# A change to a kernel

A Trainium2 kernel in raw Bass. Each change is traced through the code before it is run; then its result is given, and at the end why.

## The inputs

From the reference program:

~~~python
kernel_name = 'mk_metaformer_d1_conv_nchw256_r2_97c587'
~~~

The reference program's inputs, by name, type and shape:

~~~text
x: float32 [8, 128, 32, 32]
L0_conv_wq: float32 [256, 128, 1, 1]
L0_conv_wk: float32 [256, 128, 3, 3]
L0_conv_wv: float32 [256, 128, 3, 3]
L0_conv_mix: float32 [8, 8]
L0_conv_wo: float32 [256, 256, 1, 1]
L0_conv_bo: float32 [256]
L0_ffn_Wr: float32 [128, 8]
L0_ffn_br: float32 [8]
L0_ffn_ln_g: float32 [8, 128]
L0_ffn_ln_b: float32 [8, 128]
L0_ffn_W1: float32 [8, 128, 512]
L0_ffn_b1: float32 [8, 512]
L0_ffn_W2: float32 [8, 512, 128]
L0_ffn_b2: float32 [8, 128]
~~~

## The kernel

This version passes the check below. Parts that the changes do not touch are left out, as marked.

~~~python
import numpy as np
import concourse.bass as bass
from concourse import mybir
from contextlib import ExitStack
B, C, IMG = 8, 128, 32
TOK = IMG * IMG
HEADS, DH = 8, 32
INNER = HEADS * DH
TAPS = 9
PAD = IMG + 2
EXP, HID = 8, 512
SCALE = DH ** -0.5
P = 128
NB = 512
QC = 4
QT = TOK // QC
KC = TOK // P
UNITS = HEADS * QC
MROW = 3 * DH
VW = INNER + 2
HK = HID // P
TILES = B * TOK // NB
LO = 32
def wait(eng, sem, count):
    if isinstance(count, int) and count <= 0:
        return
    eng.wait_ge(sem, count)
def build(nc, x, wq, wk, wv, mix, wo, bo, wr, br, ln_g, ln_b, w1, b1, w2, b2,
          pos2, rot_cos, rot_sin, rank, out):
    f32, f32r = mybir.dt.float32, mybir.dt.float32r
    ALU, ACT, AX = mybir.AluOpType, mybir.ActivationFunctionType, mybir.AxisListType.X
    x_d = x.rearrange("b c h w -> b c (h w)")
    out_d = out.rearrange("b c h w -> b c (h w)")
    mid_d = nc.dram_tensor("mid", (B, C, TOK), f32, kind="Internal").ap()
    def f(ap):
        return ap.bitcast(f32)
    def bc(ap, shape):
        return ap.to_broadcast(shape)
    ctx = ExitStack()
    with ctx:
        attn = ExitStack()
        def sem(name):
            return ctx.enter_context(nc.semaphore(name))
        def keep(name, shape, dt):
            return ctx.enter_context(nc.sbuf_tensor(name, shape, dt))
        def a_sb(name, shape, dt):
            return attn.enter_context(nc.sbuf_tensor(name, shape, dt))
        PV = [ctx.enter_context(nc.psum_tensor(f"PV{i}", [P, NB], f32)) for i in range(2)]
        ST = [ctx.enter_context(nc.psum_tensor(f"ST{i}", [P, 2 * NB], f32)) for i in range(2)]
        MX = ctx.enter_context(nc.psum_tensor("MX", [P, 2 * NB], f32))
        def conv_bank(g):
            return ST[g % 4 // 2][:, g % 2 * NB:(g % 2 + 1) * NB]
# ... lines 53 to 71 left out
        vl = a_sb("vl", [P, KC, INNER], f32r)
        acc = a_sb("acc", [P, KC, INNER], f32)
        cos_sb = a_sb("cos_sb", [P, TOK], f32)
        sin_sb = a_sb("sin_sb", [P, TOK], f32)
# ... lines 76 to 83 left out
        eg = a_sb("eg", [P, NB], f32)
        mix_row = a_sb("mix_row", [1, HEADS * HEADS], f32)
        mix_sb = a_sb("mix_sb", [P, HEADS * HEADS], f32)
        bo_sb = a_sb("bo_sb", [P, 2], f32)
        nbo = a_sb("nbo", [P, 1], f32)
        raw = src[:, :, :, :].rearrange("p a b c -> p (a b c)")
        RAWC = C * TAPS
# ... lines 91 to 146 left out
        H = [ST[k // 2][:, k % 2 * NB:(k % 2 + 1) * NB] for k in range(HK)]
        Y, WB = PV[0][:, :], PV[1][:, :]
# ... lines 149 to 179 left out
        s_vhi = sem("s_vhi")
        s_vlo = sem("s_vlo")
        s_mx = sem("s_mx")
        s_red = sem("s_red")
# ... lines 184 to 191 left out
        s_acc = sem("s_acc")
        s_tr = sem("s_tr")
        s_ohi = sem("s_ohi")
        s_olo = sem("s_olo")
        s_wo = sem("s_wo")
        s_eg = sem("s_eg")
        s_gch = sem("s_gch")
        s_gate = sem("s_gate")
        s_xg = sem("s_xg")
        s_mid = sem("s_mid")
# ... lines 202 to 228 left out
        t_hh = sem("t_hh")
        t_hh1 = sem("t_hh1")
        t_hl = sem("t_hl")
        t_bc = sem("t_bc")
        t_wb = sem("t_wb")
        t_y = sem("t_y")
        t_yd = sem("t_yd")
        t_ya = sem("t_ya")
        t_out = [sem(f"t_out{i}") for i in range(2)]
        NLINK_R = 12
        def par_of(k):
            k %= 2 * QC
            return k // QC, k % QC, k % 2
        block = ctx.enter_context(nc.Block())
        @block.sync
        def _(sp):
            for w, d in enumerate((wk, wv)):
                for oc in range(2):
                    sp.dma_start(raw_c[w][oc], d.rearrange("o c y x -> o (c y x)")[oc * P:(oc + 1) * P, :]).then_inc(s_wload, 16)
            sp.dma_start(xt[:, :], x_d[0, :, :]).then_inc(s_xt, 16)
            for oc in range(2):
                sp.dma_start(raw_q[oc], wq.rearrange("o c y x -> o (c y x)")[oc * P:(oc + 1) * P, :]).then_inc(s_wload, 16)
                sp.dma_start(raw_o[oc], wo.rearrange("o c y x -> o (c y x)")[oc * P:(oc + 1) * P, :]).then_inc(s_wload, 16)
            sp.dma_start(pos_sb[:, :], pos2).then_inc(s_tload, 16)
            sp.dma_start(cos_sb[:, :], rot_cos).then_inc(s_tload, 16)
            sp.dma_start(sin_sb[:, :], rot_sin).then_inc(s_tload, 16)
            sp.dma_start(mix_row[:, :], mix.rearrange("h g -> (h g)").rearrange("(a n) -> a n", a=1)).then_inc(s_tload, 16)
            sp.dma_start(bo_sb[:, :], bo.rearrange("(a p) -> p a", p=P), allow_slow_non_contiguous=True).then_inc(s_tload, 16)
            def stacks(b, h):
                par, c, r = h % 2, h // 4, h % 4 * DH
                if h == 0:
                    wait(sp, s_rlo, b * 8 + 6)
                wait(sp, s_st, b * 64 + 8 * h - 8)
                for row, part in enumerate((2, 3, 2)):
                    sp.dma_start(f(kst[par][row * DH:(row + 1) * DH, :]), src[r:r + DH, part, c, :]).then_inc(s_stk[par], 16)
                for row, part in enumerate((0, 0, 1)):
                    sp.dma_start(f(qst[par][row * DH:(row + 1) * DH, :]), src[r:r + DH, part, c, :]).then_inc(s_stk[par], 16)
            def store_mid(b, done):
                for hf in range(2):
                    wait(sp, s_gate, done + hf)
                    sp.dma_start(mid_d[b, :, hf * NB:(hf + 1) * NB], xg[:, hf * NB:(hf + 1) * NB]).then_inc(s_mid, 16)
            def batch(b):
                nxt = 1 if isinstance(b, int) else (b + 1) % B
                ready = 1 if isinstance(b, int) else sp.snap(b + 1)
                x_next = x_d[nxt, :, :] if isinstance(b, int) else x_d[sp.snap(nxt), :, :]
                wait(sp, s_xin, ready)
                sp.dma_start(xt[:, :], x_next).then_inc(s_xt, 16)
                if not isinstance(b, int):
                    store_mid(b - 1, sp.snap(b * 2 - 1))
                    wait(sp, s_mid, sp.snap(b * 32))
                sp.dma_start(xg[:, :], x_d[b, :, :]).then_inc(s_xg, 16)
                for h in range(HEADS):
                    stacks(b, h)
            batch(0)
            with sp.Fori(1, B) as b:
                batch(b)
            store_mid(B - 1, 2 * B - 1)
            wait(sp, s_gate, 2 * B)
            sp.dma_start(vec_row[:, 0, :], ln_g).then_inc(t_vec, 16)
            sp.dma_start(vec_row[:, 1, :], ln_b).then_inc(t_vec, 16)
            sp.dma_start(b1_row[:, :], b1.rearrange("e (k p) -> (e k) p", p=P)).then_inc(t_vec, 16)
            sp.dma_start(b2_sb[:, :], b2).then_inc(t_vec, 16)
            sp.dma_start(wr_sb[:, :], wr).then_inc(t_vec, 16)
            sp.dma_start(br_row[:, :], br.rearrange("(a n) -> a n", a=1)).then_inc(t_vec, 16)
            sp.dma_start(rank_row[:, :], rank).then_inc(t_vec, 16)
            sp.dma_start(w1raw[:, :, :], w1.rearrange("e d h -> d e h")).then_inc(t_load, 16)
            sp.dma_start(w2raw, w2.rearrange("e (k p) d -> p e k d", p=P)).then_inc(t_load, 16)
            wait(sp, s_mid, 32 * B)
            def load_tile(it, par):
                sp.dma_start(xm[par][:, :], mid_d[it, :, par * NB:(par + 1) * NB]).then_inc(t_xm[par], 16)
            def store_tile(it, par, added):
                wait(sp, t_ya, added)
                sp.dma_start(out_d[it, :, par * NB:(par + 1) * NB], ya[par][:, :]).then_inc(t_out[par], 16)
            load_tile(0, 0)
            load_tile(0, 1)
            with sp.Fori(0, B - 1) as it:
                added = [sp.snap(it * 16 + 2 + EXP * (par + 1)) for par in range(2)]
                begun = [sp.snap(it * 2 + par + 1) for par in range(2)]
                for par in range(2):
                    store_tile(it, par, added[par])
                    wait(sp, t_yi, begun[par])
                    load_tile(it + 1, par)
            for par in range(2):
                store_tile(B - 1, par, (B - 1) * 16 + 2 + EXP * (par + 1))
            for par in range(2):
                sp.wait_ge(t_out[par], 16 + 16 * B)
        @block.gpsimd
        def _(pool):
            nc.gpsimd.memset(ident[:, :], 0.0).then_inc(s_const, 1)
            pool.wait_ge(s_const, 1)
            nc.gpsimd.affine_select(out=ident[:, :], in_=ident[:, :], compare_op=ALU.not_equal, fill=1.0,
                                    base=0, pattern=[[-1, P]], channel_multiplier=1).then_inc(s_const, 1)
            nc.gpsimd.memset(mean_w[:, :], 1.0 / C).then_inc(s_const, 1)
            nc.gpsimd.memset(mean_c[:, :], 1.0 / C).then_inc(s_const, 1)
            nc.gpsimd.memset(ones_row[:, :], 1.0).then_inc(s_const, 1)
            nc.gpsimd.memset(f(xh[:, :]), 0.0).then_inc(s_const, 1)
            nc.gpsimd.memset(f(xl[:, :]), 0.0).then_inc(s_const, 1)
            nc.gpsimd.memset(f(mcol[:, :, :, :]), 0.0).then_inc(s_const, 1)
            nc.gpsimd.memset(f(vh[:, :, INNER:VW]), 1.0).then_inc(s_const, 1)
            nc.gpsimd.memset(tmp[:, :, :], 0.0).then_inc(s_acc, 2)
            def add(n, k, p):
                ic = k % QC * 2 + p
                wait(pool, s_nrm, 2 * n + p + 3)
                wait(pool, s_acc, 2 * n + p + 2)
                nc.gpsimd.tensor_tensor(acc[:, ic, :], acc[:, ic, :], tmp[:, p, :], ALU.add).then_inc(s_acc, 1)
            def rotate(b, g):
                a, s = rot_a[g % 2], rot_s[g % 2]
                wait(pool, s_rf, b * 8 + g + 1)
                nc.gpsimd.tensor_tensor(s, s, sin_sb[:, g % 2 * NB:(g % 2 + 1) * NB], ALU.mult).then_inc(s_rot, 1)
                wait(pool, s_rot, b * 8 + g + 1)
                nc.gpsimd.tensor_tensor(a, a, s, ALU.add).then_inc(s_rr, 1)
            with pool.Fori(0, B) as b:
                for g in range(8):
                    rotate(b, g)
                with pool.Fori(0, HEADS // 2) as hp:
                    for k in range(2 * QC):
                        for p in range(2):
                            add(b * UNITS + hp * 8 + k, k, p)
            wait(pool, s_gate, 2 * B)
            nc.gpsimd.memset(sel32[:, :, :], 0.0).then_inc(t_cst, 1)
            pool.wait_ge(t_cst, 1)
            for i in range(2):
                nc.gpsimd.affine_select(out=sel32[:, :, :], in_=sel32[:, :, :], compare_op=ALU.not_equal, fill=1.0,
                                        base=-LO * i, pattern=[[-1, EXP], [0, P]], channel_multiplier=1).then_inc(t_cst, 1)
                pool.wait_ge(t_cst, 2 + i)
            nc.gpsimd.memset(e_const[:, :], float(np.e)).then_inc(t_cst, 1)
            for i in range(2):
                nc.gpsimd.memset(f(wst[i][:, :]), 0.0).then_inc(t_cst, 1)
            for i in range(2):
                nc.gpsimd.memset(ya[i][:, :], 0.0).then_inc(t_out[i], 16)
            nc.gpsimd.memset(ty[0][:, :], 0.0).then_inc(t_ya, 2)
            def square1(t):
                wait(pool, t_c1, t + 1)
                nc.gpsimd.tensor_tensor(fs[:, :], fc[:, :], fc[:, :], ALU.mult).then_inc(t_q1, 1)
            def square2(t):
                wait(pool, t_c2, t + 1)
                nc.gpsimd.tensor_tensor(fs[:, :], fc[:, :], fc[:, :], ALU.mult).then_inc(t_q2, 1)
            def exp_logits(t):
                wait(pool, t_d, t + 1)
                flat = r_d[:, :, :].rearrange("p a e -> p (a e)")
                nc.gpsimd.tensor_tensor(r_e[:, :, :].rearrange("p a e -> p (a e)"),
                                        e_const[:, 0:1].to_broadcast([P, R4 * EXP]), flat, ALU.pow).then_inc(t_ex, 1)
# ... lines 371 to 389 left out
            tile(B - 1, 0, True)
            tile(B - 1, 1, False)
        setup = []
        for w in range(2):
# ... lines 394 to 403 left out
        SB = 4
        @block.tensor
        def _(pe):
            def mm(o, w, m, start, stop):
                return nc.tensor.matmul(o, w, m, start=start, stop=stop)
            def split3(o, wh, wl, mh, ml, start, stop):
                mm(o, wh, ml, start, False)
                mm(o, wl, mh, False, False)
                return mm(o, wh, mh, False, stop)
            pe.wait_ge(s_const, 9)
            pe.wait_ge(s_ones, 2)
# ... lines 415 to 421 left out
            pe.wait_ge(s_tload, 16 * 5)
            mm(PV[0][:, 0:HEADS * HEADS], ones_row[:, :], mix_row[:, :], True, True).then_inc(s_mixp, 1)
            def prepare(n, k):
                if not isinstance(n, int) or n > 0:
                    if k < 6:
                        wait(pe, s_red, n * 2 * UNITS + 2 * k - 11)
# ... lines 428 to 450 left out
            def prepared(n, k):
                if k in (2, 3):
                    wait(pe, s_cent, n * 2 + k - 1)
                if k == 4:
                    wait(pe, s_rsq, n * 10 + 1)
                if k == 5:
                    wait(pe, s_xn, n * 3 + 1)
            img = [t[:, :].rearrange("p (y x) -> p y x", x=PAD) for t in (xh, xl)]
            def conv(b, g, taps=None):
                kind, c, hf = g // 4, g % 4 // 2, g % 2
                if g == 0:
                    wait(pe, s_xin, b + 1)
                if g >= 4 and (taps is None or taps[0] == 0):
                    wait(pe, s_rf, b * 8 + g - 3)
                o = conv_bank(g).rearrange("p (y x) -> p y x", x=IMG)
                every = [4] if kind == 0 else list(range(TAPS))
                for t in taps or every:
                    dy, dx = t // 3, t % 3
                    m = [i[:, hf * 16 + dy:hf * 16 + dy + 16, dx:dx + IMG] for i in img]
                    if kind == 0:
                        w = [s[:, c * P:(c + 1) * P] for s in (wqh, wql)]
                    else:
                        w = [s[:, kind - 1, t, c * P:(c + 1) * P] for s in (wch, wcl)]
                    last = split3(o, w[0], w[1], m[0], m[1], t == every[0], t == every[-1])
                if t == every[-1]:
                    last.then_inc(s_cv, 1)
            def out_transpose(n, hf):
                if hf == 0:
                    wait(pe, s_acc, (n + 1) * 2 * UNITS + 2)
                for c in range(2):
                    if hf == 1:
                        wait(pe, s_olo, n * 4 + c + 1)
                    for j in range(4):
                        last = nc.tensor.transpose(PV[c][:, j * P:(j + 1) * P],
                                                   acc[:, 4 * hf + j, c * P:(c + 1) * P], ident[:, :])
                    last.then_inc(s_tr, 1)
            def out_project(n, hf):
                wait(pe, s_olo, n * 4 + 2 * hf + 2)
                if hf == 1:
                    wait(pe, s_gate, n * 2 + 1)
                for o in range(2):
                    for c in range(2):
                        cols = slice(o * P, (o + 1) * P)
                        last = split3(MX[:, o * NB:(o + 1) * NB], woh[:, c, cols], wol[:, c, cols],
                                      oh[:, c, :], ol[:, c, :], c == 0, c == 1)
                last.then_inc(s_wo, 1)
            def v_transpose(b, g):
                wait(pe, s_vt, b * 4 + g + 1)
                if g >= 2:
                    wait(pe, s_vlo, b * 4 + g - 1)
                for j in range(4):
                    last = nc.tensor.transpose(PV[g % 2][:, j * P:(j + 1) * P], vt[g % 2][:, j * P:(j + 1) * P], ident[:, :])
                last.then_inc(s_vT, 1)
            def max_scores(n, k, p, head=None):
                st, q, _ = par_of(k)
                if p == 0:
                    wait(pe, s_mrow, n)
                    if q == 0:
                        wait(pe, s_stk[st], head)
                else:
                    wait(pe, s_red, 2 * n + 1)
                for i in range(2):
                    last = mm(MX[:, i * NB:(i + 1) * NB], qst[st][0:MROW, q * QT + p * P:q * QT + (p + 1) * P],
                              kst[st][0:MROW, i * NB:(i + 1) * NB], True, True)
                last.then_inc(s_mx, 1)
            def max_row(n, k):
                wait(pe, s_red, 2 * n + 2)
                for p in range(2):
                    last = mm(MX[:, p * P:(p + 1) * P], mcol[:, k % 2, p, :], negid[:, :], True, True)
                last.then_inc(s_mt, 1)
            def scores(n, k, p):
                st, q, _ = par_of(k)
                if p == 0:
                    wait(pe, s_mrow, n + 1)
                wait(pe, s_ex, 2 * n + p - 1)
                for j in range(4):
                    jc = 4 * p + j
                    last = mm(ST[p][:, j * QT:(j + 1) * QT], kst[st][:, jc * P:(jc + 1) * P],
                              qst[st][:, q * QT:(q + 1) * QT], True, True)
                last.then_inc(s_st, 1)
            def values(n, k, p, jcs):
                e = k % 2
                for jc in jcs:
                    if jc == 0:
                        wait(pe, s_nrm, 2 * n + p + 1)
                    if p == 0 and jc % 4 == 0:
                        wait(pe, s_lo, 2 * n + jc // 4 + 1)
                    hi, lo = (t[:, e, jc, p * P:(p + 1) * P] for t in (Eh, El))
                    mm(PV[p][:, 0:VW], lo, vh[:, jc, :], jc == 0, False)
                    mm(PV[p][:, 0:INNER], hi, vl[:, jc, :], False, False)
                    last = mm(PV[p][:, 0:VW], hi, vh[:, jc, :], False, jc == KC - 1)
                if KC - 1 in jcs:
                    last.then_inc(s_pv, 1)
            def pair(n0, stk_next, last=False, b=None):
                for k in range(2 * QC):
                    n = n0 + k
                    head = stk_next[(k + 2) // QC] if (k + 2) % QC == 0 else None
                    for p in range(2):
                        values(n, k, p, range(0, 2))
                        if p == 0 and not (last and k == 7):
                            max_row(n + 1, k + 1)
                        if last and p == 1:
                            if 2 <= k <= 6:
                                prepare(b + 1, k)
                        values(n, k, p, range(2, 4))
                        if not (last and k == 7):
                            scores(n + 1, k + 1, p)
                        if not (last and k >= 6):
                            if last and p == 1:
                                prepared(b + 1, k)
                            max_scores(n + 2, k + 2, p, head)
                        values(n, k, p, range(4, KC))
            def batch(b):
                prev = None if isinstance(b, int) else b - 1
                n = b * UNITS
                for g in range(5):
                    conv(b, g)
                if prev is not None:
                    out_transpose(prev, 0)
                conv(b, 5)
                if prev is not None:
                    out_project(prev, 0)
                    out_transpose(prev, 1)
                conv(b, 6)
                if prev is not None:
                    out_project(prev, 1)
                conv(b, 7)
                conv(b, 8)
                max_scores(n, 0, 0, b * 384 + 96)
                conv(b, 9)
                v_transpose(b, 0)
                max_scores(n, 0, 1)
                conv(b, 10)
                v_transpose(b, 1)
                max_row(n, 0)
                conv(b, 11, range(0, 5))
                max_scores(n + 1, 1, 0)
                scores(n, 0, 0)
                conv(b, 11, range(5, TAPS))
                v_transpose(b, 2)
                max_scores(n + 1, 1, 1)
                v_transpose(b, 3)
                wait(pe, s_vlo, b * 4 + 4)
                scores(n, 0, 1)
                with pe.Fori(0, HEADS // 2 - 1) as hp:
                    pair(n + hp * 8, [None, b * 384 + hp * 96 + 96, b * 384 + hp * 96 + 192])
                pair(n + UNITS - 8, [None, b * 384 + 384, None], True, b)
            pe.wait_ge(s_negid, 1)
            for k in range(2, 7):
                prepare(0, k)
            batch(0)
            with pe.Fori(1, B) as b:
                batch(b)
            for hf in range(2):
                out_transpose(B - 1, hf)
                out_project(B - 1, hf)
            pe.wait_ge(s_gate, 2 * B)
            pe.wait_ge(t_vec, 16 * 7)
            for i in range(2):
                nc.tensor.transpose(PV[0][:, i * EXP:(i + 1) * EXP], vec_row[:, i, :], ident[0:EXP, 0:EXP])
            nc.tensor.transpose(PV[0][:, 32:64], b1_row[:, :], ident[0:EXP * HK, 0:EXP * HK])
            mm(PV[0][:, 64:64 + EXP], ones_row[:, :], br_row[:, :], True, True)
            mm(PV[0][:, 80:80 + EXP], ones_row[:, :], rank_row[:, :], True, True).then_inc(t_col, 1)
            pe.wait_ge(t_load, 32)
            pe.wait_ge(t_colv, 1)
            for e in range(EXP):
                for k in range(HK):
                    c = e * HK + k
                    last = mm(PV[1][:, c:c + 1], w1raw[:, e, k * P:(k + 1) * P], vec_col[:, 1, e:e + 1], True, True)
            last.then_inc(t_lnb, 1)
            def mean1(it, par):
                wait(pe, t_xm[par], (it + 1) * 16)
                wait(pe, t_whl, it * 2 + par)
                mm(PR, mean_w[:, :], xm[par][:, :], True, True).then_inc(t_m1, 1)
            def token_mean(signal):
                for j in range(R4):
                    last = mm(PR[:, 2 * j:2 * j + 2], fs[:, j * P:(j + 1) * P], mean_c[:, :], True, True)
                last.then_inc(signal, 1)
            def token_spread(signal):
                for j in range(R4):
                    last = mm(PR[:, j * P:(j + 1) * P], frs[:, 1, j:j + 1].to_broadcast([P, P]), ident[:, :], True, True)
                last.then_inc(signal, 1)
            def var1(t):
                wait(pe, t_q1, t + 1)
                token_mean(t_v1)
            def spread1(t):
                wait(pe, t_r1, t + 1)
                token_spread(t_b1)
            def mean2(t):
                wait(pe, t_a, t + 1)
                wait(pe, t_yi, t)
                for j in range(R4):
                    mm(LG[:, j * EXP:(j + 1) * EXP], fa[:, j * P:(j + 1) * P], wr_sb[:, :], True, True)
                mm(PR, mean_w[:, :], fa[:, :], True, True).then_inc(t_m2, 1)
            def var2(t):
                wait(pe, t_q2, t + 1)
                token_mean(t_v2)
            def spread2(t):
                wait(pe, t_r2, t + 1)
                token_spread(t_b2n)
            def route_transpose(t):
                wait(pe, t_w, t + 1)
                wait(pe, t_xn, t + 1)
                for j in range(R4):
                    last = nc.tensor.transpose(PR[0:EXP, j * P:(j + 1) * P], r_w[:, j, :], ident[:, :])
                last.then_inc(t_wT, 1)
            def bias2(t):
                wait(pe, t_w32, (t + 1) * 2)
                mm(B2, b2_sb[:, :], wt32[:, :], True, True).then_inc(t_b2, 1)
            def hidden(s, e, par):
                for k in range(HK):
                    wait(pe, t_gl, 4 * s - 3 + k)
                    cols = slice(k * P, (k + 1) * P)
                    split3(H[k], w1h[:, e, cols], w1l[:, e, cols], xnh[par][:, :], xnl[par][:, :], True, True).then_inc(t_h, 1)
            def spread(t, s, e, par):
                wait(pe, t_wb, s)
                if e == 0:
                    wait(pe, t_whl, t + 1)
                mm(WB, sel[:, e, :], wst[par][:, :], True, True).then_inc(t_bc, 1)
            def project(s, e):
                i = e % 2
                wait(pe, t_yd, s + 1)
                for k in range(HK):
                    if k % 2 == 0:
                        wait(pe, t_hl, 2 * s + k // 2 + 1)
                    last = split3(Y, w2h[:, e, k, :], w2l[:, e, k, :], hh[:, i, k, :], hl[:, i, k, :], k == 0, k == HK - 1)
                last.then_inc(t_y, 1)
# ... lines 678 to 722 left out
            tile(B - 1, 0, True)
            tile(B - 1, 1, False)
        @block.scalar
        def _(act):
            def copy(o, i, func=ACT.Copy, **kw):
                return nc.scalar.activation(o, i, func, **kw)
# ... lines 729 to 733 left out
            def square(n):
                wait(act, s_cent, 2 * n + 2)
                copy(ln_s, ln_x, ACT.Square).then_inc(s_sq, 1)
            def input_hi(n):
                wait(act, s_xn, 3 * n + 3)
                inner = xh[:, :].rearrange("p (y x) -> p y x", x=PAD)[:, 1:IMG + 1, 1:IMG + 1]
                copy(inner, ln_x.rearrange("p (y x) -> p y x", x=IMG)).then_inc(s_xhi, 1)
            def rot_hi(b, g):
                kind, c, hf = g // 4, g % 4 // 2, g % 2
                wait(act, s_rr, b * 8 + g + 1)
                copy(src[:, 2 * kind, c, hf * NB:(hf + 1) * NB].bitcast(f32r), rot_a[g % 2]).then_inc(s_rhi, 1)
            def out_hi(n, hf):
                for c in range(2):
                    wait(act, s_tr, n * 4 + 2 * hf + c + 1)
                    if hf == 1:
                        wait(act, s_wo, n * 2 + 1)
                    copy(oh[:, c, :], PV[c][:, :]).then_inc(s_ohi, 1)
            def gate_exp(n, hf):
                wait(act, s_wo, n * 2 + hf + 1)
                if hf == 1:
                    wait(act, s_gate, n * 2 + 1)
                copy(eg[:, :], MX[:, NB:2 * NB], ACT.Exp, bias=nbo[:, 0:1], scale=-1.0).then_inc(s_eg, 1)
            def v_copy(b, g):
                wait(act, s_cv, b * 12 + 8 + g + 1)
                if g >= 2:
                    wait(act, s_vT, b * 4 + g - 1)
                copy(vt[g % 2][:, :], conv_bank(g)).then_inc(s_vt, 1)
            def v_hi(b, g):
                c, hf = g // 2, g % 2
                wait(act, s_vT, b * 4 + g + 1)
                copy(vh[:, 4 * hf:4 * hf + 4, c * P:(c + 1) * P],
                     PV[g % 2][:, :].rearrange("p (j o) -> p j o", o=P)).then_inc(s_vhi, 1)
            def row_copy(n, k):
                st, q, _ = par_of(k)
                wait(act, s_mt, n + 1)
                copy(qst[st][MROW:MROW + 1, q * QT:(q + 1) * QT], MX[MROW:MROW + 1, 0:QT]).then_inc(s_mrow, 1)
            def exps(n, k, p):
                wait(act, s_st, 2 * n + p + 1)
                copy(Eh[:, k % 2, 4 * p:4 * p + 4, :].rearrange("p a b -> p (a b)"), ST[p][:, :], ACT.Exp, scale=SCALE)
                wait(act, s_lo, 2 * n + p - 1)
                copy(E32[:, p, :], ST[p][:, :], ACT.Exp, scale=SCALE).then_inc(s_ex, 1)
            def pair(n0, last=False, b=None):
                for k in range(2 * QC):
                    if not (last and k == 7):
                        row_copy(n0 + k + 1, k + 1)
                        for p in range(2):
                            exps(n0 + k + 1, k + 1, p)
                        if last and k == 3:
                            square(b + 1)
                    else:
                        input_hi(b + 1)
            def batch(b):
                prev = None if isinstance(b, int) else b - 1
                for g in range(5):
                    rot_hi(b, g)
                if prev is not None:
                    out_hi(prev, 0)
                rot_hi(b, 5)
                if prev is not None:
                    gate_exp(prev, 0)
                    out_hi(prev, 1)
                rot_hi(b, 6)
                if prev is not None:
                    gate_exp(prev, 1)
                rot_hi(b, 7)
                v_copy(b, 0)
                v_copy(b, 1)
                v_hi(b, 0)
                v_copy(b, 2)
                v_hi(b, 1)
                row_copy(b * UNITS, 0)
                exps(b * UNITS, 0, 0)
                v_copy(b, 3)
                v_hi(b, 2)
                v_hi(b, 3)
                exps(b * UNITS, 0, 1)
                with act.Fori(0, HEADS // 2 - 1) as hp:
                    pair(b * UNITS + hp * 8)
                pair(b * UNITS + UNITS - 8, True, b)
            act.wait_ge(s_mix, 2)
            square(0)
            input_hi(0)
            batch(0)
            with act.Fori(1, B) as b:
                batch(b)
            for hf in range(2):
                out_hi(B - 1, hf)
                gate_exp(B - 1, hf)
            act.wait_ge(s_gate, 2 * B)
            act.wait_ge(t_cst, 3)
            copy(sel[:, :, :], sel32[:, :, :]).then_inc(t_sel, 1)
            act.wait_ge(t_load, 32)
            copy(w2h[:, :, :, :], w2raw).then_inc(t_whi, 1)
            act.wait_ge(t_scale, 1)
            copy(w1h[:, :, :], w1raw[:, :, :]).then_inc(t_whi, 1)
            def input_hi2(t, par):
                wait(act, t_xn, t + 1)
                copy(xnh[par][:, :], fc[:, :]).then_inc(t_xnh, 1)
            def route_copy(t, par):
                wait(act, t_wT, t + 1)
                copy(wst[par][0:EXP, :], PR[0:EXP, :]).then_inc(t_w32, 1)
                copy(wt32[:, :], PR[0:EXP, :]).then_inc(t_w32, 1)
            def gelus(s, e):
                i = e % 2
                for k in range(HK):
                    wait(act, t_h, 4 * s + k + 1)
                    copy(h32[:, i, k, :], H[k], ACT.Gelu, bias=b1_col[:, e * HK + k:e * HK + k + 1]).then_inc(t_gl, 1)
                    if k == 2:
                        wait(act, t_gl, 4 * s + 2)
                        copy(hh[:, i, 0:2, :].rearrange("p a b -> p (a b)"),
                             h32[:, i, 0:2, :].rearrange("p a b -> p (a b)")).then_inc(t_hh, 1)
            def spread_copy(s, e):
                wait(act, t_bc, s + 1)
                wait(act, t_yd, s)
                copy(wb[e % 2][:, :], WB).then_inc(t_wb, 1)
            def tile(it, par, more):
                t = it * 2 + par
                for e in range(EXP):
                    s = it * 16 + par * EXP + e
                    if e < EXP - 1 or more:
                        gelus(s + 1, (e + 1) % EXP)
                        spread_copy(s + 1, (e + 1) % EXP)
                    if more and e == 5:
                        input_hi2(t + 1, 1 - par)
                    if more and e == 6:
                        route_copy(t + 1, 1 - par)
            input_hi2(0, 0)
# ... lines 861 to 868 left out
            tile(B - 1, 0, True)
            tile(B - 1, 1, False)
        @block.vector
        def _(dve):
            tt, ts, stt = nc.vector.tensor_tensor, nc.vector.tensor_scalar, nc.vector.scalar_tensor_tensor
            for i in range(2):
                nc.vector.memset(f(kst[i][MROW:MROW + 1, :]), 1.0).then_inc(s_ones, 1)
            for g, (hi, lo, srcs) in enumerate(setup):
                dve.wait_ge(s_wThi, g + 1)
                tt(lo, conv_bank(g)[:, 0:len(srcs) * P].rearrange("p (a o) -> p a o", o=P), f(hi), ALU.subtract).then_inc(s_wTlo, 1)
            dve.wait_ge(s_mixp, 1)
            nc.vector.tensor_copy(mix_sb[:, :], PV[0][:, 0:HEADS * HEADS]).then_inc(s_mix, 1)
            ts(nbo[:, :], bo_sb[:, 1:2], -1.0, None, ALU.mult).then_inc(s_mix, 1)
            nc.vector.memset(acc[:, :, :], 0.0).then_inc(s_nrm, 2)
            def rsqrt(v, y, t, variance, eps, chain, base, done):
                i32 = mybir.dt.int32
                steps = [lambda: ts(v, variance, eps, None, ALU.add),
                         lambda: ts(y.bitcast(i32), v.bitcast(i32), -0.5, float(0x5f3759df), ALU.mult, ALU.add)]
                for _ in range(3):
                    steps += [lambda: stt(t, y, -0.5, y, ALU.mult, ALU.mult),
                              lambda: tt(t, t, v, ALU.mult),
                              lambda: stt(y, t, 1.5, y, ALU.add, ALU.mult)]
                for i, step in enumerate(steps[:-1]):
                    step().then_inc(chain, 1)
                    dve.wait_ge(chain, base + i + 1)
                steps[-1]().then_inc(done, 1)
# ... lines 895 to 908 left out
            def input_lo(n):
                wait(dve, s_xhi, n + 1)
                hi, lo = (t[:, :].rearrange("p (y x) -> p y x", x=PAD)[:, 1:IMG + 1, 1:IMG + 1] for t in (xh, xl))
                tt(lo, ln_x.rearrange("p (y x) -> p y x", x=IMG), f(hi), ALU.subtract).then_inc(s_xin, 1)
            swap = [i ^ 1 for i in range(32)]
            def rotate(b, g):
                hf, bank = g % 2, conv_bank(g)
                wait(dve, s_cv, b * 12 + g + 1)
                if g >= 2:
                    wait(dve, s_rlo, b * 8 + g - 1)
                tt(rot_a[g % 2], bank, cos_sb[:, hf * NB:(hf + 1) * NB], ALU.mult)
                nc.vector.stream_shuffle(rot_s[g % 2], bank, swap).then_inc(s_rf, 1)
            def rot_lo(b, g):
                kind, c, hf = g // 4, g % 4 // 2, g % 2
                cols = slice(hf * NB, (hf + 1) * NB)
                wait(dve, s_rhi, b * 8 + g + 1)
                tt(src[:, 2 * kind + 1, c, cols].bitcast(f32r), rot_a[g % 2], src[:, 2 * kind, c, cols],
                   ALU.subtract).then_inc(s_rlo, 1)
            def out_lo(n, hf):
                for c in range(2):
                    wait(dve, s_ohi, n * 4 + 2 * hf + c + 1)
                    tt(ol[:, c, :], PV[c][:, :], f(oh[:, c, :]), ALU.subtract).then_inc(s_olo, 1)
            def gate(n, hf):
                cols = slice(hf * NB, (hf + 1) * NB)
                base = n * 6 + hf * 3
                wait(dve, s_eg, n * 2 + hf + 1)
                ts(eg[:, :], eg[:, :], 1.0, None, ALU.add).then_inc(s_gch, 1)
                wait(dve, s_gch, base + 1)
                nc.vector.reciprocal(eg[:, :], eg[:, :]).then_inc(s_gch, 1)
                wait(dve, s_gch, base + 2)
                stt(eg[:, :], MX[:, 0:NB], bo_sb[:, 0:1], eg[:, :], ALU.add, ALU.mult).then_inc(s_gch, 1)
                wait(dve, s_gch, base + 3)
                wait(dve, s_xg, n * 16 + 16)
                tt(xg[:, cols], xg[:, cols], eg[:, :], ALU.add).then_inc(s_gate, 1)
            def v_lo(b, g):
                c, hf = g // 2, g % 2
                at = (slice(None), slice(4 * hf, 4 * hf + 4), slice(c * P, (c + 1) * P))
                wait(dve, s_vhi, b * 4 + g + 1)
                tt(vl[at], PV[g % 2][:, :].rearrange("p (j o) -> p j o", o=P), f(vh[at]), ALU.subtract).then_inc(s_vlo, 1)
            def take_max(n, k, p):
                wait(dve, s_mx, 2 * n + p + 1)
                nc.vector.tensor_reduce(mcol[:, k % 2, p, MROW:MROW + 1], MX[:, :], AX, ALU.max).then_inc(s_red, 1)
            def exp_lo(n, k, p):
                wait(dve, s_ex, 2 * n + p + 1)
                at = (slice(None), k % 2, slice(4 * p, 4 * p + 4), slice(None))
                tt(El[at].rearrange("p a b -> p (a b)"), E32[:, p, :], f(Eh[at]).rearrange("p a b -> p (a b)"),
                   ALU.subtract).then_inc(s_lo, 1)
            def normalise(n, k, p, head):
                wait(dve, s_pv, 2 * n + p + 1)
                nc.vector.reciprocal(rl[:, p:p + 1], PV[p][:, INNER:INNER + 1]).then_inc(s_rl, 1)
                m = mix_sb[:, bass.ds(head * HEADS, HEADS)].rearrange("p (g a) -> p g a", a=1).to_broadcast([P, HEADS, DH])
                wait(dve, s_rl, 2 * n + p + 1)
                wait(dve, s_acc, 2 * n + p + 1)
                stt(tmp[:, p, :].rearrange("p (g d) -> p g d", d=DH), PV[p][:, 0:INNER].rearrange("p (g d) -> p g d", d=DH),
                    rl[:, p:p + 1], m, ALU.mult, ALU.mult).then_inc(s_nrm, 1)
            def pair(n0, h0, last=False, b=None):
                for k in range(2 * QC):
                    n, head = n0 + k, h0 + k // QC
                    for p in range(2):
                        if not (last and k >= 6):
                            take_max(n + 2, k + 2, p)
                        if last and k == 7:
                            if p == 0:
                                prepare(b + 1, 7)
                            else:
                                input_lo(b + 1)
                        normalise(n, k, p, head)
                        if not (last and k == 7):
                            exp_lo(n + 1, k + 1, p)
                        if last and 2 <= k <= 6 and p == 0:
                            prepare(b + 1, k)
            def batch(b):
                prev = None if isinstance(b, int) else b - 1
                n = b * UNITS
                rotate(b, 0)
                for g in range(1, 5):
                    rotate(b, g)
                    rot_lo(b, g - 1)
                if prev is not None:
                    out_lo(prev, 0)
                rotate(b, 5)
                rot_lo(b, 4)
                rot_lo(b, 5)
                if prev is not None:
                    gate(prev, 0)
                    out_lo(prev, 1)
                rotate(b, 6)
                rot_lo(b, 6)
                if prev is not None:
                    gate(prev, 1)
                    wait(dve, s_tr, prev * 4 + 4)
                    nc.vector.memset(acc[:, :, :], 0.0)
                rotate(b, 7)
                rot_lo(b, 7)
                take_max(n, 0, 0)
                v_lo(b, 0)
                take_max(n, 0, 1)
                v_lo(b, 1)
                take_max(n + 1, 1, 0)
                exp_lo(n, 0, 0)
                v_lo(b, 2)
                take_max(n + 1, 1, 1)
                v_lo(b, 3)
                exp_lo(n, 0, 1)
                with dve.Fori(0, HEADS // 2 - 1) as hp:
                    pair(n + hp * 8, hp * 2)
                pair(n + UNITS - 8, HEADS - 2, True, b)
            dve.wait_ge(s_tload, 16 * 5)
            for k in range(2, 8):
                prepare(0, k)
            input_lo(0)
            batch(0)
            with dve.Fori(1, B) as b:
                batch(b)
            for hf in range(2):
                out_lo(B - 1, hf)
                gate(B - 1, hf)
            dve.wait_ge(s_gate, 2 * B)
            dve.wait_ge(t_col, 1)
            nc.vector.tensor_copy(vec_col[:, :, :].rearrange("p a e -> p (a e)"), PV[0][:, 0:2 * EXP])
            nc.vector.tensor_copy(br_sb[:, :], PV[0][:, 64:64 + EXP])
            nc.vector.tensor_copy(rank_sb[:, :], PV[0][:, 80:80 + EXP])
            nc.vector.tensor_copy(b1_col[:, :], PV[0][:, 32:64]).then_inc(t_colv, 1)
            dve.wait_ge(t_lnb, 1)
            dve.wait_ge(t_colv, 1)
            tt(b1_col[:, :], PV[1][:, 0:EXP * HK], b1_col[:, :], ALU.add).then_inc(t_colv, 1)
            for e in range(EXP):
                last = ts(w1raw[:, e, :], w1raw[:, e, :], vec_col[:, 0, e:e + 1], None, ALU.mult)
            last.then_inc(t_scale, 1)
            dve.wait_ge(t_whi, 1)
            tt(w2l[:, :, :, :], w2raw, f(w2h[:, :, :, :]), ALU.subtract).then_inc(t_wlo, 1)
            dve.wait_ge(t_whi, 2)
            tt(w1l[:, :, :], w1raw[:, :, :], f(w1h[:, :, :]), ALU.subtract).then_inc(t_wlo, 1)
            def centre1(t, par):
                wait(dve, t_m1, t + 1)
                tt(fc[:, :], xm[par][:, :], PR, ALU.subtract).then_inc(t_c1, 1)
            def rstd1(t):
                wait(dve, t_v1, t + 1)
                rsqrt(frs[:, 0, :], frs[:, 1, :], frs[:, 2, :], PR[:, 0:2 * R4:2], 1e-5, t_rsq, t * 20, t_r1)
            def norm1(t):
                wait(dve, t_b1, t + 1)
                tt(fa[:, :], fc[:, :], PR, ALU.mult).then_inc(t_a, 1)
            def centre2(t):
                wait(dve, t_m2, t + 1)
                wait(dve, t_a, t + 1)
                tt(fc[:, :], fa[:, :], PR, ALU.subtract).then_inc(t_c2, 1)
            def rstd2(t):
                wait(dve, t_v2, t + 1)
                rsqrt(frs[:, 0, :], frs[:, 1, :], frs[:, 2, :], PR[:, 0:2 * R4:2], 1e-5, t_rsq, t * 20 + 10, t_r2)
            def norm2(t):
                wait(dve, t_b2n, t + 1)
                tt(fc[:, :], fc[:, :], PR, ALU.mult).then_inc(t_xn, 1)
            def split2(t, par):
                wait(dve, t_xnh, t + 1)
                tt(xnl[par][:, :], fc[:, :], f(xnh[par][:, :]), ALU.subtract).then_inc(t_xnl, 1)
            def over(v):
                return v.rearrange("p (a o) -> p a o", o=1).to_broadcast([P, R4, EXP])
# ... lines 1066 to 1069 left out
                def __init__(self, t):
                    self.t, self.n = t, 0
                def __call__(self, instruction):
                    self.n += 1
                    instruction.then_inc(t_rc, 1)
                    dve.wait_ge(t_rc, self.t * NLINK_R + self.n)
            def top2(t):
                link = Links(t)
                link(tt(lg[all3], LG.rearrange("p (a e) -> p a e", e=EXP), br_b, ALU.add))
                link(nc.vector.tensor_reduce(r_m[:, 0, :], lg[all3], AX, ALU.max))
                tt(r_d[all3], lg[all3], over(r_m[:, 0, :]), ALU.subtract).then_inc(t_d, 1)
                link(tt(r_c[all3], lg[all3], over(r_m[:, 0, :]), ALU.is_equal))
                link(tt(r_c[all3], r_c[all3], rank_b, ALU.mult))
                link(nc.vector.tensor_reduce(r_m[:, 1, :], r_c[all3], AX, ALU.max))
                link(tt(r_o1[all3], r_c[all3], over(r_m[:, 1, :]), ALU.is_equal))
                link(stt(r_l2[all3], r_o1[all3], -3.0e38, lg[all3], ALU.mult, ALU.add))
                link(nc.vector.tensor_reduce(r_m[:, 2, :], r_l2[all3], AX, ALU.max))
                link(tt(r_c[all3], r_l2[all3], over(r_m[:, 2, :]), ALU.is_equal))
                link(tt(r_c[all3], r_c[all3], rank_b, ALU.mult))
                link(nc.vector.tensor_reduce(r_m[:, 3, :], r_c[all3], AX, ALU.max))
                link(tt(r_o2[all3], r_c[all3], over(r_m[:, 3, :]), ALU.is_equal))
                assert link.n == NLINK_R
            t_wc = sem("t_wc")
            def weigh(t):
                tt(r_o1[all3], r_o1[all3], r_o2[all3], ALU.add).then_inc(t_wc, 1)
                wait(dve, t_ex, t + 1)
                dve.wait_ge(t_wc, t * 4 + 1)
                tt(r_e[all3], r_e[all3], r_o1[all3], ALU.mult).then_inc(t_wc, 1)
                dve.wait_ge(t_wc, t * 4 + 2)
                nc.vector.tensor_reduce(r_m[:, 4, :], r_e[all3], AX, ALU.add).then_inc(t_wc, 1)
                dve.wait_ge(t_wc, t * 4 + 3)
                nc.vector.reciprocal(r_m[:, 5, :], r_m[:, 4, :]).then_inc(t_wc, 1)
                dve.wait_ge(t_wc, t * 4 + 4)
                tt(r_w[all3], r_e[all3], over(r_m[:, 5, :]), ALU.mult).then_inc(t_w, 1)
            def route_lo(t, par):
                wait(dve, t_w32, (t + 1) * 2)
                tt(wst[par][LO:LO + EXP, :], PR[0:EXP, :], f(wst[par][0:EXP, :]), ALU.subtract).then_inc(t_whl, 1)
            def start_sum(it, par):
                wait(dve, t_b2, it * 2 + par + 1)
                wait(dve, t_out[par], it * 16 + 16)
                tt(ya[par][:, :], xm[par][:, :], B2, ALU.add).then_inc(t_yi, 1)
            def gelu_lo(s, e):
                i = e % 2
                pairs = [(t[:, i, 2 * j:2 * j + 2, :].rearrange("p a b -> p (a b)")) for j in range(2) for t in (hl, h32, hh)]
                wait(dve, t_hh, s + 1)
                tt(pairs[0], pairs[1], f(pairs[2]), ALU.subtract).then_inc(t_hl, 1)
                wait(dve, t_gl, 4 * s + 4)
                nc.vector.tensor_copy(pairs[5], pairs[4]).then_inc(t_hh1, 1)
                wait(dve, t_hh1, s + 1)
                tt(pairs[3], pairs[4], f(pairs[5]), ALU.subtract).then_inc(t_hl, 1)
            def weight_out(s, e):
                wait(dve, t_y, s + 1)
                wait(dve, t_wb, s + 1)
                wait(dve, t_ya, s + 1)
                tt(ty[e % 2][:, :], Y, wb[e % 2][:, :], ALU.mult).then_inc(t_yd, 1)
            def tile(it, par, more):
                t = it * 2 + par
                for e in range(EXP):
                    s = it * 16 + par * EXP + e
                    if more and e == 6:
                        split2(t + 1, 1 - par)
                    if e < EXP - 1 or more:
# ... lines 1132 to 1163 left out
            start_sum(0, 0)
            nc.vector.memset(rl2 := ty[1][:, 0:1], 0.0).then_inc(t_yd, 1)
            gelu_lo(0, 0)
            with dve.Fori(0, B - 1) as it:
                tile(it, 0, True)
                tile(it, 1, True)
            tile(B - 1, 0, True)
            tile(B - 1, 1, False)
_INS = ["x", "L0_conv_wq", "L0_conv_wk", "L0_conv_wv", "L0_conv_mix", "L0_conv_wo", "L0_conv_bo",
        "L0_ffn_Wr", "L0_ffn_br", "L0_ffn_ln_g", "L0_ffn_ln_b", "L0_ffn_W1", "L0_ffn_b1", "L0_ffn_W2", "L0_ffn_b2"]
def position_tables():
# ... lines 1175 to 1192 left out
    return [np.ascontiguousarray(t, dtype=one) for t in (
        pos2, np.tile(cos, (P // DH, 1)), np.tile(sin * sign, (P // DH, 1)), rank)]
def kernel(**inputs):
    import concourse.bacc as _bacc
    from concourse import mybir as _mybir
    from concourse.bass_utils import run_bass_kernel_spmd as _run
    nc = _bacc.Bacc("TRN2", target_bir_lowering=False, num_devices=1)
    arrays, args = {}, []
    def give(name, a):
        arrays[name] = a
        args.append(nc.dram_tensor(name, a.shape, _mybir.dt.from_np(a.dtype), kind="ExternalInput").ap())
# ... lines 1204 to 1207 left out
    args.append(nc.dram_tensor("out_0_dram", (B, C, IMG, IMG), _mybir.dt.float32, kind="ExternalOutput").ap())
# ... lines 1209 to 1212 left out
~~~

## The check

Each version is built for the chip and then run in the instruction-level simulator with its race detector on. The run must end, and the outputs must be finite and agree with the reference within bounds. A version can fail by a data race, a semaphore race, a deadlock, NaN or inf, wrong values, a read of memory that it has not written, or a refusal by the build. The simulator fills memory that was never written with NaN and refuses most reads of bytes that still belong to an earlier tile.

## Change 1, to the kernel above

~~~diff
--- before.py
+++ after.py
@@ -273,11 +273,12 @@
                 x_next = x_d[nxt, :, :] if isinstance(b, int) else x_d[sp.snap(nxt), :, :]
                 wait(sp, s_xin, ready)
                 sp.dma_start(xt[:, :], x_next).then_inc(s_xt, 16)
+                stacks(b, 0)
                 if not isinstance(b, int):
                     store_mid(b - 1, sp.snap(b * 2 - 1))
                     wait(sp, s_mid, sp.snap(b * 32))
                 sp.dma_start(xg[:, :], x_d[b, :, :]).then_inc(s_xg, 16)
-                for h in range(HEADS):
+                for h in range(1, HEADS):
                     stacks(b, h)
             batch(0)
             with sp.Fori(1, B) as b:
@@ -305,9 +306,9 @@
                 added = [sp.snap(it * 16 + 2 + EXP * (par + 1)) for par in range(2)]
                 begun = [sp.snap(it * 2 + par + 1) for par in range(2)]
                 for par in range(2):
-                    store_tile(it, par, added[par])
                     wait(sp, t_yi, begun[par])
                     load_tile(it + 1, par)
+                    store_tile(it, par, added[par])
             for par in range(2):
                 store_tile(B - 1, par, (B - 1) * 16 + 2 + EXP * (par + 1))
             for par in range(2):
@@ -541,7 +542,9 @@
                     last = mm(PV[p][:, 0:VW], hi, vh[:, jc, :], False, jc == KC - 1)
                 if KC - 1 in jcs:
                     last.then_inc(s_pv, 1)
-            def pair(n0, stk_next, last=False, b=None):
+            def pair(n0, stk_next, last=False, b=None, split=None):
+                if split is not None:
+                    wait(pe, s_vlo, split)
                 for k in range(2 * QC):
                     n = n0 + k
                     head = stk_next[(k + 2) // QC] if (k + 2) % QC == 0 else None
@@ -563,19 +566,22 @@
             def batch(b):
                 prev = None if isinstance(b, int) else b - 1
                 n = b * UNITS
-                for g in range(5):
+                for g in range(4):
                     conv(b, g)
                 if prev is not None:
                     out_transpose(prev, 0)
-                conv(b, 5)
+                conv(b, 4)
                 if prev is not None:
                     out_project(prev, 0)
                     out_transpose(prev, 1)
+                conv(b, 5)
                 conv(b, 6)
                 if prev is not None:
                     out_project(prev, 1)
                 conv(b, 7)
                 conv(b, 8)
+                if prev is not None:
+                    wait(pe, s_gate, b * 2)
                 max_scores(n, 0, 0, b * 384 + 96)
                 conv(b, 9)
                 v_transpose(b, 0)
@@ -590,10 +596,9 @@
                 v_transpose(b, 2)
                 max_scores(n + 1, 1, 1)
                 v_transpose(b, 3)
-                wait(pe, s_vlo, b * 4 + 4)
                 scores(n, 0, 1)
                 with pe.Fori(0, HEADS // 2 - 1) as hp:
-                    pair(n + hp * 8, [None, b * 384 + hp * 96 + 96, b * 384 + hp * 96 + 192])
+                    pair(n + hp * 8, [None, b * 384 + hp * 96 + 96, b * 384 + hp * 96 + 192], split=b * 4 + 4)
                 pair(n + UNITS - 8, [None, b * 384 + 384, None], True, b)
             pe.wait_ge(s_negid, 1)
             for k in range(2, 7):
@@ -784,15 +789,17 @@
                         input_hi(b + 1)
             def batch(b):
                 prev = None if isinstance(b, int) else b - 1
-                for g in range(5):
+                for g in range(2):
                     rot_hi(b, g)
                 if prev is not None:
                     out_hi(prev, 0)
-                rot_hi(b, 5)
+                rot_hi(b, 2)
+                rot_hi(b, 3)
                 if prev is not None:
                     gate_exp(prev, 0)
                     out_hi(prev, 1)
-                rot_hi(b, 6)
+                for g in range(4, 7):
+                    rot_hi(b, g)
                 if prev is not None:
                     gate_exp(prev, 1)
                 rot_hi(b, 7)
@@ -981,23 +988,25 @@
                 prev = None if isinstance(b, int) else b - 1
                 n = b * UNITS
                 rotate(b, 0)
-                for g in range(1, 5):
+                for g in range(1, 4):
                     rotate(b, g)
                     rot_lo(b, g - 1)
-                if prev is not None:
-                    out_lo(prev, 0)
-                rotate(b, 5)
-                rot_lo(b, 4)
-                rot_lo(b, 5)
+                    if g == 2 and prev is not None:
+                        out_lo(prev, 0)
+                rot_lo(b, 3)
+                rotate(b, 4)
                 if prev is not None:
                     gate(prev, 0)
                     out_lo(prev, 1)
+                    wait(dve, s_tr, prev * 4 + 4)
+                    nc.vector.memset(acc[:, :, :], 0.0)
+                rot_lo(b, 4)
+                rotate(b, 5)
+                rot_lo(b, 5)
                 rotate(b, 6)
                 rot_lo(b, 6)
                 if prev is not None:
                     gate(prev, 1)
-                    wait(dve, s_tr, prev * 4 + 4)
-                    nc.vector.memset(acc[:, :, :], 0.0)
                 rotate(b, 7)
                 rot_lo(b, 7)
                 take_max(n, 0, 0)
@@ -1007,8 +1016,8 @@
                 take_max(n + 1, 1, 0)
                 exp_lo(n, 0, 0)
                 v_lo(b, 2)
+                v_lo(b, 3)
                 take_max(n + 1, 1, 1)
-                v_lo(b, 3)
                 exp_lo(n, 0, 1)
                 with dve.Fori(0, HEADS // 2 - 1) as hp:
                     pair(n + hp * 8, hp * 2)
~~~

### Trace

1. Hunks in order.
 - SP `batch`: `stacks(b, 0)` moves ahead of `store_mid` and the `xg` load; touches `kst[0]`, `qst[0]`, `src`, `s_rlo`, `s_st`, `s_stk[0]`.
 - SP tail loop: `load_tile(it + 1, par)` precedes `store_tile(it, par, ...)`; `xm`, `ya`, `t_yi`, `t_ya`.
 - PE `pair`: new `split` wait on `s_vlo`.
 - PE `batch`: out-projection work of the previous batch is placed earlier among the convs; new `wait(pe, s_gate, b * 2)`; `ST`, `PV`, `MX`.
 - PE: the `s_vlo` wait before `scores(n, 0, 1)` is removed and becomes `split=b * 4 + 4`.
 - ACT `batch`: `out_hi` and `gate_exp` move earlier among the `rot_hi` calls.
 - DVE `batch`: `out_lo`, `gate(prev, 0)` and the `acc` memset move earlier.
 - DVE: `v_lo(b, 3)` precedes `take_max(n + 1, 1, 1)`.

2. Early `stacks(b, 0)`, readiness of its source. It reads `src[r:r + DH, part, 0, :]`, parts 0 to 3. Chunk c=0 is written for g = 0, 1, 4, 5. The wait is `s_rlo >= b*8+6`. DVE still issues `rot_lo` as 0, 1, ..., 7, so 6 means g=0..5 are done, and each `rot_lo` waited on `s_rhi`. For b=1 the value is 14: eight from batch 0 plus six. The source is ready.

3. Is the destination free? `s_st >= b*64-8`; for b=1 this is 56, which means scores for n=0..27 are complete. Head 6, the last user of `qst[0]`, is n=24..27. Its `max_scores` and `max_row` come earlier on PE, and its `row_copy` precedes its scores through `s_mrow`. The DMA rows are 0..95, and row 96 is not touched. Closed by the `s_st` wait.

4. What did the old position imply? Formerly `s_stk[0]` at `b*384+96` followed `s_mid >= b*32`, hence both gates of b-1, so `max_scores(n, 0, 0)` could not overwrite `MX` while `gate(prev, 1)` read it. That chain is gone. The added `wait(pe, s_gate, b * 2)` supplies it: for b=1, 2 means `gate(0, 0)` and `gate(0, 1)` have completed. `gate_exp(prev, 1)` also reads MX, and `gate` waited on its `s_eg`. The bank hazard on MX closes.

5. Does SP deadlock? `stacks(1, 0)` needs `s_rlo` 14, so DVE must pass `gate(0, 0)`, which needs `s_xg >= 16`. That load was issued in `batch(0)`. `gate(0, 1)` needs the same value. Neither needs `store_mid(0)`. The new xg load for batch 1 still waits `s_mid >= 32`, after both gates. For a middle trip b=4 the waits are `s_rlo` 38, `s_st` 248, `s_mid` 128; for b=7 they are 62, 440 and 224, with the same shape.

6. The cross-engine order for b=1.
 - PE: conv 0..3, then `out_transpose(0,0)` (adds of batch 0 precede pool's rotates).
 - ACT: `rot_hi` 0 and 1, then `out_hi(0,0)` on `s_tr` 1, 2.
 - DVE: rotate 0, 1, `rot_lo` 0, rotate 2, `rot_lo` 1, `out_lo(0,0)`, then rotate 3. Rotate 2 needs `s_rlo` 9, given by `rot_lo` 0; rotate 3 needs 10; rotate 4 needs 11, given by `rot_lo` 2.
 - PE conv 4 needs `s_rf` 9 (rotate 0). `out_project(0,0)` needs `s_olo` 2, then `out_transpose(0,1)` needs 1 and 2.
 - ACT after `rot_hi` 2, 3: `gate_exp(0,0)` on `s_wo` 1, `out_hi(0,1)` on `s_tr` 3, 4.
 - DVE after rotate 4: `gate(0,0)`, `out_lo(0,1)`, memset, `rot_lo` 4.
 Each wait is fed by something earlier in the other queues, so no cycle appears here.

7. The second half of that order. Conv 5 and 6 need `s_rf` 10 and 11. DVE rotates 5 and 6 use them; ACT does `rot_hi` 4..6, then `gate_exp(0,1)`. PE `out_project(0,1)` needs `s_olo` 4 and `s_gate` 1, both already given. `gate(0,1)` follows, then rotate 7 uses conv 7. Conv 8 needs `s_rf` 13 (rotate 4). PE's new wait at `s_gate` 2 needs nothing behind it in PE. No cycle.

8. Are `PV`, `oh`, `ol`, `eg` safe? `out_transpose(prev, 1)` waits per bank on `s_olo`; `out_hi(prev, 1)` waits `s_wo`; `out_lo(prev, 1)` follows `s_ohi`; `gate_exp(prev, 1)` waits `s_gate`. All functions are unaltered. `v_transpose(b, 0)` writes PV[0] after PE has waited for `s_olo` n*4+4. Safe.

9. The earlier `acc` memset. It keeps `wait(dve, s_tr, prev * 4 + 4)`, so all transposes out of acc are complete. Pool's next add waits `s_nrm` from a `normalise` later in DVE's queue, which the Trainium skill calls strict FIFO. It also says DRAIN is no visibility fence for an immediately dependent read, yet many waited DVE instructions separate these two. Old accumulation is finished because PE waited `s_acc`. No hazard.

10. Removed `s_vlo` wait before `scores(n, 0, 1)`. That writes ST[1], formerly conv 10 and 11, read by `v_copy` 2 and 3. `v_transpose(b, 3)` just before it waits `s_vt >= b*4+4`, so both reads are complete. The consumers that need vl and a free PV are `values`, and `pair` now opens with `s_vlo >= b*4+4`: 4 for b=0, 32 for b=7. Later hp trips repeat a met wait; the final pair, without `split`, follows three guarded trips.

11. `v_lo(b, 3)` ahead of `take_max(n + 1, 1, 1)`: does it loop back? It needs `v_hi(b, 3)`, hence `v_transpose(b, 3)`, which follows `max_scores(n + 1, 1, 1)` on PE. That needs `s_red` 2n+3, from `take_max(n + 1, 1, 0)`, already earlier on DVE. The transpose needs `s_vlo` b*4+2, also earlier. `v_copy(b, 3)` follows `exps(n, 0, 0)`, which needs only `scores(n, 0, 0)`. No dependence on the delayed `take_max`.

12. Tail loop. `xm[par]` is read by `mean1`, `centre1` and `start_sum`. `begun` is it*2+par+1, given by `start_sum(it, par)` itself: 1, 2 for it=0; 13, 14 for it=6. `centre1` is earlier and waited on `mean1`. The old `t_ya` wait was not needed for xm. `start_sum(it+1, 0)` needs `store(it, 0)`, issued before SP turns to par 1. `t_xm` counts are unchanged. The bodies of `tile` are left out, but no wait here depends on a later store.

13. Aliases in the omitted declaration lines cannot be checked for `kst[0]` against `oh` or `ol`; no printed line shows such sharing. For b=0 the prev branches vanish and `stacks(0, 0)` waits `s_rlo` 6, reached without xg.

14. Weighing: the riskiest new access is `max_scores(n, 0, 0)` overwriting MX after the stacks were advanced, closed by `wait(pe, s_gate, b * 2)`. The moved `s_vlo` wait is closed by `split`. No fault was found; the forecast is that the version passes, with hidden aliasing as the residual doubt.

Verdict before the run: it passes the check (chance of passing: 85 in 100).

### Result

The version passed the check.

## Why change 1 passed

A near version failed with a data race:

~~~text
PsumBankConflict: PSUM bank conflict (core 0): PE WRITE(MX) and the earlier Activation READ(MX) both use PSUM bank 7, partitions 0-31, and nothing orders them: the earlier instruction is Activation instruction #209 and engine PE is only synchronized with Activation instructions through #207.
Prior Instruction I-6116 : ACT Activation wait:S[s_gate]>=R[Activation_tmp_6086] out=[dt.float32@eg_set:[[512, 128], [1, 512]]] in=[dt.float32@MX_set+512:[[1024, 128], [1, 512]], dt.float32@nbo_set:[[1, 128], [1, 1]], -1, 0] func=ActivationFunctionType.Exp  update:S[s_eg]++1
[cut]
~~~

From that version to this one:

~~~diff
--- before.py
+++ after.py
@@ -581,4 +581,6 @@
                 conv(b, 7)
                 conv(b, 8)
+                if prev is not None:
+                    wait(pe, s_gate, b * 2)
                 max_scores(n, 0, 0, b * 384 + 96)
                 conv(b, 9)
~~~

The place most easily broken is the first write of `MX` after the `out_project(prev, ...)` writes in a batch, `max_scores(n, 0, 0, b * 384 + 96)`, while `gate_exp(prev, 1)` and `gate(prev, 1)` still read it. In the passing kernel `stacks(b, 0)` came after `store_mid` and `wait(sp, s_mid, sp.snap(b * 32))`. So `wait(pe, s_stk[st], head)` implied both gates of the previous batch.

The change issues `stacks(b, 0)` first, behind only the earlier `s_xin` wait, `s_rlo >= b * 8 + 6` and `s_st`. `rot_lo(b, 5)` precedes `gate(prev, 1)` on the Vector queue, so `s_stk` no longer says anything about that gate.

The added `wait(pe, s_gate, b * 2)` restores the order. `gate(prev, 1)` makes that count, after waiting on `s_eg` from the Exp and reading `MX[:, 0:NB]` itself.

The near version lacks only this wait. Its message names a PE write of `MX` against I-6116, an Exp reading `MX` at +512 with a wait on `s_gate`, which is `gate_exp(prev, 1)`. The PE instruction is cut; it is likely the `i = 1` matmul of `max_scores`.

The deciding rule, that two engines on one PSUM bank and quadrant must be ordered, is in the message and in the Trainium skill's PSUM page.

On a chip. No chip run of this version is shown, and a pass in the simulator leaves that open.

The trace in hindsight. The forecast was right. Step 4 decided it: it found the lost `s_mid` chain and the wait that replaces it, and the near version's message confirms that hazard. One wording is false. Step 11 says `exps(n, 0, 0)` "needs only `scores(n, 0, 0)`"; the code also has `wait(act, s_lo, 2 * n + p - 1)`, here 2n-1, which the previous batch's `exp_lo` has already met, so its conclusion stands. Step 12 rests partly on the left-out `tile` bodies, and step 13 leaves aliasing open because declarations are not printed; the pass settles both for the simulator only.

To carry over. When a DMA is issued earlier, list every ordering that its semaphore carried to other engines by way of the waits it used to follow, and check that each PSUM bank protected only through that chain is still ordered by another wait, direct or through other engines.
